# A change to a kernel

A Trainium2 kernel in raw Bass. Each change is traced through the code before it is run; then its result is given, and at the end why.

## The inputs

The reference program's inputs, by name, type and shape:

~~~text
L0_attn_inputs: float32 [32, 256, 128]
L0_attn_Wq: float32 [128, 64]
L0_attn_Wk: float32 [128, 64]
L0_attn_Wg1: float32 [128, 16]
L0_attn_Wg2: float32 [16, 64]
L0_attn_Wv: float32 [128, 128]
L0_attn_Wg: float32 [128, 128]
L0_attn_bg: float32 [128]
L0_attn_Wo: float32 [128, 128]
L0_ffn_router_w: float32 [8, 128]
L0_ffn_w1: float32 [8, 128, 256]
L0_ffn_w2: float32 [8, 256, 128]
~~~

## The kernel

This version passes the check below. Parts that the changes do not touch are left out, as marked.

~~~python
from contextlib import ExitStack
import concourse.bass as bass
from concourse import mybir
ALU = mybir.AluOpType
ACT = mybir.ActivationFunctionType
AX_X = mybir.AxisListType.X
F32 = mybir.dt.float32
F16 = mybir.dt.float16
U32 = mybir.dt.uint32
I32 = mybir.dt.int32
P = 128
TILES = 4
TOK = TILES * P
HEADS, DK, DV = 16, 4, 8
KW = HEADS * DK
SW = HEADS * DK * DV
EXPERTS = 8
FH = 2
GATE_NORM = 16.0
EPS = 1e-5
CQ, CK, CG, CV, CO, CR, CW = 0, 64, 128, 192, 320, 448, 456
PAIRS = [(a, c) for a in range(EXPERTS) for c in range(a + 1, EXPERTS)]
NC = len(PAIRS)
NT = 64
SLOTS = (NT * P + NC * (P - 1)) // P
SPARE = SLOTS - NT
REGION = NT * P + P
WORDS = 131
PA, PB, TOKEN = 128, 129, 130
RING = 10
FIRST_STEP = 3
LENT = 2
LAST_PASS_STEP = 15
GROUPS = 4
GT = NT // GROUPS
GB = GT // TILES
BACK = 4
def gla_moe_kernel(nc, x, Wq, Wk, Wg1, Wg2, Wv, Wg, bg, Wo, router_w, w1, w2, out):
    blocks = x.shape[0] * x.shape[1] // TOK
    assert blocks * TILES == NT
    slots = nc.dram_tensor("slots", [NC * REGION + SPARE * P, WORDS], F32)
    mixed = nc.dram_tensor("mixed", [NT * P, P], F32)
    xb = x.rearrange("(n s) (c p) d -> n c p s d", s=2, p=P)
    ob = out.rearrange("(n s) (c p) d -> n c p s d", s=2, p=P)
    gb = mixed.rearrange("(n s c p) d -> n c p s d", s=2, c=2, p=P)
    with ExitStack() as ctx:
        def sb(name, shape, dt=F32):
            return ctx.enter_context(nc.sbuf_tensor(name, shape, dt))
        def sem(name):
            return ctx.enter_context(nc.semaphore(name))
        def ps(name, shape=(P, 512), dt=F32):
            return ctx.enter_context(nc.psum_tensor(name, list(shape), dt))
        h_ps = [ps(f"h_ps{i}") for i in range(2)]
        y_ps = [ps(f"y_ps{i}") for i in range(2)]
        turn_ps = ps("turn_ps", (P, 1024), F16)
        state_ps = ps("state_ps")
        misc_ps = [ps(f"misc_ps{i}") for i in range(2)]
        logit_ps, route_ps = (h_ps[0], y_ps[0]), h_ps[1]
        xs = sb("xs", [P, NT, P])
        row = sb("row", [P, NT, WORDS])
        xt = [sb(f"xt{b}", [P, 2, TOK], F16) for b in range(blocks)]
        wall_hi, wall_lo = sb("wall_hi", [P, CW], F16), sb("wall_lo", [P, CW], F16)
        w1_hi = [sb(f"w1_hi{f}", [P, EXPERTS * P], F16) for f in range(FH)]
        w1_lo = [sb(f"w1_lo{f}", [P, EXPERTS * P], F16) for f in range(FH)]
        w2_sb = [sb(f"w2_sb{f}", [P, EXPERTS * P]) for f in range(FH)]
        wo = sb("wo", [P, P])
        ident, ident16 = sb("ident", [P, P]), sb("ident16", [P, P], F16)
        tri, decay_sum, same_head = sb("tri", [P, P]), sb("decay_sum", [P, P]), sb("same_head", [P, 2, P])
        ones16, late_half, early_half = sb("ones16", [P, P], F16), sb("late_half", [P, 1]), sb("early_half", [P, 1])
        bg_two, ones_two = sb("bg_two", [2, P], F16), sb("ones_two", [2, P], F16)
        minus_half = sb("minus_half", [P, GT])
        expert_at, row_at, pad_at = sb("expert_at", [1, 2 * P], I32), sb("row_at", [1, P], I32), sb("pad_at", [1, NC], I32)
        place_u = sb("place_u", [P, NT], U32)
        proj = [sb(f"proj{i}", [P, TILES, CR]) for i in range(2)]
        q_dec, k_dec = sb("q_dec", [P, TILES, KW]), sb("k_dec", [P, TILES, KW])
        kg_neg, log_g = sb("kg_neg", [P, TILES, KW]), sb("log_g", [P, TILES, KW])
        e_pos, e_neg = sb("e_pos", [P, TILES, KW]), sb("e_neg", [P, TILES, KW])
        o_var, o_r = sb("o_var", [P, TILES * HEADS]), sb("o_r", [P, TILES * HEADS])
        o_ve, o_ln = sb("o_ve", [P, TILES * HEADS]), sb("o_ln", [P, TILES * HEADS])
        span_dec, past, q_turned = sb("span_dec", [P, 1]), sb("past", [P, 2, P]), sb("q_turned", [P, P])
        kv = [sb(f"kv{i}", [P, SW]) for i in range(4)]
        gate_t = sb("gate_t", [P, TILES, P])
        with ExitStack() as early:
            def eb(name, shape, dt=F32):
                return early.enter_context(nc.sbuf_tensor(name, shape, dt))
            w1_raw = eb("w1_raw", [P, EXPERTS, 256])
            wall = eb("wall", [P, CW])
            wg1_in, wg2_in, router_in = eb("wg1_in", [P, 16]), eb("wg2_in", [16, KW]), eb("router_in", [EXPERTS, P])
            wg1_t, vmean, bg_row = eb("wg1_t", [16, P]), eb("vmean", [P, HEADS]), eb("bg_row", [1, P])
            first_half = eb("first_half", [P, P])
            bg_hi, bg_lo = eb("bg_hi", [1, P], F16), eb("bg_lo", [1, P], F16)
            pad = eb("pad", [P, WORDS])
            stats = [eb(f"stats{i}", [P, GT, 6]) for i in range(2)]
            mean_sum, mean_gap, var_sum, gap_sq, var_all, var_eps = (
                eb(n, [P, GT]) for n in ("mean_sum", "mean_gap", "var_sum", "gap_sq", "var_all", "var_eps"))
            rstd, shift = [eb(f"rstd{i}", [P, GT]) for i in range(2)], [eb(f"shift{i}", [P, GT]) for i in range(2)]
            xn = [eb(f"xn{i}", [P, TILES, P]) for i in range(4)]
            rev, code28, iota_p = eb("rev", [P, EXPERTS]), eb("code28", [P, NC]), eb("iota_p", [P, 1])
            step_a, step_b, full = eb("step_a", [P, NC]), eb("step_b", [P, NC]), eb("full", [NC, NT])
            before, upto = eb("before", [P, P], F16), eb("upto", [NC, 2 * NC], F16)
            token = eb("token", [P, NT], I32)
            logit, hit, hit_w, pick = (eb(n, [P, GT, EXPERTS]) for n in ("logit", "hit", "hit_w", "pick"))
            max1, max2, rank1, rank2, gap, gap_t, first, rank_a, rank_b, code, prod_a, share = (
                eb(n, [P, GT]) for n in ("max1", "max2", "rank1", "rank2", "gap", "gap_t", "first", "rank_a", "rank_b",
                                         "code", "prod_a", "share"))
            is_pair, upto_now = eb("is_pair", [P, GT, NC], F16), eb("upto_now", [P, GT, NC], F16)
            group, seen = eb("group", [P, GB + 1, NC], F16), eb("seen", [P, NC], F16)
            class_at, class_row, class_col = eb("class_at", [P, NC]), eb("class_row", [P, NC]), eb("class_col", [NC, 1])
            count, fills, tiles_of, tiles_row, pad_f = (
                eb("count", [NC, 1]), eb("fills", [NC, NT]), eb("tiles_of", [NC, 1]), eb("tiles_row", [NC, P], F16),
                eb("pad_f", [NC, 1]))
            group_base, place = eb("group_base", [P, GB, NC]), eb("place", [P, GT, NC])
            place_f = eb("place_f", [P, GT])
            ended, skip, took_a, took_b, took_r = (eb(n, [P, NC]) for n in ("ended", "skip", "took_a", "took_b", "took_r"))
            row_sum, expert_f = eb("row_sum", [P, 1]), eb("expert_f", [P, 3])
        slot = [sb(f"slot{i}", [P, WORDS]) for i in range(RING)]
        slot_t = [sb(f"slot_t{i}", [P, 2 * P], F16) for i in range(3)]
        h_act = [sb(f"h_act{i}", [P, 512]) for i in range(3)]
        ya = [sb(f"ya{i}", [P, P]) for i in range(2)]
        mix = [sb(f"mix{i}", [P, 2, P]) for i in range(2)]
        mix_t = [sb(f"mix_t{i}", [P, 2, P]) for i in range(2)]
        silu = [sb(f"silu{i}", [P, 2, P]) for i in range(RING // 2)]
        qs = [sb(f"qs{i}", [P, SW]) for i in range(2)]
        o, o_sq = sb("o", [P, TILES, P]), sb("o_sq", [P, TILES, P])
        o_n, go = sb("o_n", [P, TILES, P]), sb("go", [P, TILES, P])
        gate = [sb(f"gate{i}", [P, TILES, P]) for i in range(2)]
        go_t = sb("go_t", [P, TOK])
        back = [sb(f"back{i}", [P, TILES, P]) for i in range(BACK)]
        x_loaded = [sem(f"x_loaded{b}") for b in range(blocks)]
        w_small, w1_loaded, w2_loaded, pad_stored = sem("w_small"), sem("w1_loaded"), sem("w2_loaded"), sem("pad_stored")
        consts, pad_made, tokens_made, w1_high, w1_split = (
            sem("consts"), sem("pad_made"), sem("tokens_made"), sem("w1_high"), sem("w1_split"))
        wprep, wprep_pe, split_done, bg_split = sem("wprep"), sem("wprep_pe"), sem("split_done"), sem("bg_split")
        bias_ready = sem("bias_ready")
        ln_step, rstd_done, shift_done, hi_done, lo_done = (
            sem("ln_step"), sem("rstd_done"), sem("shift_done"), sem("hi_done"), sem("lo_done"))
        xn_done, stats_done = sem("xn_done"), sem("stats_done")
        xt_turned, xt_done, logits_done = sem("xt_turned"), sem("xt_done"), sem("logits_done")
        route, table, gap_done, gap_t_done = sem("route"), sem("table"), sem("gap_done"), sem("gap_t_done")
        counted, totals_done, tiles_counted, fills_summed, experts_known, experts_turned, table_done, places_done = (
            sem("counted"), sem("totals_done"), sem("tiles_counted"), sem("fills_summed"), sem("experts_known"),
            sem("experts_turned"), sem("table_done"), sem("places_done"))
        pads_known, tokens_kept = sem("pads_known"), sem("tokens_kept")
        sent = [sem(f"sent{b}") for b in range(blocks)]
        proj_done, proj_copied = sem("proj_done"), sem("proj_copied")
        kg_neg_done, kg_exp_done, kg_ln_done, log_g_done = (
            sem("kg_neg_done"), sem("kg_exp_done"), sem("kg_ln_done"), sem("log_g_done"))
        decay_done, e_done, q_done, k_done = sem("decay_done"), sem("e_done"), sem("q_done"), sem("k_done")
        kv_done, state_done = sem("kv_done"), sem("state_done")
        past_summed, past_done, q_turned_done, crossed, cross_added = (
            sem("past_summed"), sem("past_done"), sem("q_turned_done"), sem("crossed"), sem("cross_added"))
# ... lines 152 to 155 left out
        go_turned, go_t_done, wo_done, attn_done = sem("go_turned"), sem("go_t_done"), sem("wo_done"), sem("attn_done")
        slot_loaded = [sem(f"slot_loaded{i}") for i in range(RING)]
        slot_turned, slot_t_done, up_done, gelu_done, down_done = (
            sem("slot_turned"), sem("slot_t_done"), sem("up_done"), sem("gelu_done"), sem("down_done"))
        ya_done, mix_done, mix_t_done, silu_done = sem("ya_done"), sem("mix_done"), sem("mix_t_done"), sem("silu_done")
        mixed_out = [sem(f"mixed_out{i}") for i in range(RING)]
        back_loaded, gated_back, summed, stored = (
            [sem(f"back_loaded{i}") for i in range(BACK)], [sem(f"gated_back{i}") for i in range(BACK)], sem("summed"),
            sem("stored"))
        PROJ_SLOTS = (0, 1, 4, 5)
        STATE_SLOTS = (0, 2, 3, 4)
        PAIRS_OF_SLOTS = (SLOTS + 1) // 2
        STEPS = blocks + 2
        CONSTS = 45
        def wait(eng, s, value):
            if value > 0:
                eng.wait_ge(s, value)
        def units(step, e, ahead):
            u = 8 * (step - FIRST_STEP) + e + ahead
            return u if 0 <= u < SLOTS else None
        def last_pass(step, e):
            def due(b):
                return max(8 * LAST_PASS_STEP + b // 2, 8 * (b + 3))
            return [b for b in range(blocks) if min(due(b), 8 * STEPS - 1) == 8 * step + e]
        def last_of_pair(v):
            return min(2 * v + 2, SLOTS)
        def row_hi(t):
            return row[:, t, 0:P // 2].bitcast(F16)
        def row_lo(t):
            return row[:, t, P // 2:P].bitcast(F16)
        def lent(b):
            return 1 <= b < LENT
        ROUTE = 33
        LAST_UNIT_STEP = FIRST_STEP + (SLOTS + 7) // 8
        block = ctx.enter_context(nc.Block())
        @block.sync
        def _(sp):
            def load_x(b):
                for c in range(2):
                    t = TILES * b + 2 * c
                    sp.dma_start(xs[:, t:t + 2, :], xb[b, c]).then_inc(x_loaded[b], 16)
            load_x(0)
            for dst, src in ((wall[:, CQ:CQ + KW], Wq), (wall[:, CK:CK + KW], Wk), (wall[:, CV:CV + P], Wv),
                             (wall[:, CO:CO + P], Wg), (wg1_in[:, :], Wg1), (wg2_in[:, :], Wg2),
                             (router_in[:, :], router_w), (wo[:, :], Wo),
                             (bg_row[:, :], bg.rearrange("(a n) -> a n", a=1))):
                sp.dma_start(dst, src).then_inc(w_small, 16)
            for b in range(1, blocks):
                load_x(b)
            sp.dma_start(w1_raw[:, :, :], w1.rearrange("e d f -> d e f")).then_inc(w1_loaded, 16)
            for f in range(FH):
                sp.dma_start(w2_sb[f][:, :].rearrange("p (e d) -> p e d", d=P),
                             w2[:, f * P:(f + 1) * P, :].rearrange("e p d -> p e d")).then_inc(w2_loaded, 16)
            sp.wait_ge(bg_split, 2)
            sp.dma_start(bg_two[0:1, :], bg_hi[:, :]).then_inc(bias_ready, 16)
            sp.dma_start(bg_two[1:2, :], bg_lo[:, :]).then_inc(bias_ready, 16)
            sp.wait_ge(pad_made, 2)
            for i in range(SPARE):
                sp.dma_start(slots[NC * REGION + i * P:NC * REGION + (i + 1) * P, :], pad[:, :]).then_inc(pad_stored, 16)
            sp.wait_ge(pads_known, 1)
            for c in range(NC):
                at = sp.value_load(pad_at[0:1, c:c + 1], min_val=0, max_val=NC * REGION - P)
                sp.dma_start(slots[bass.ds(at, P), :], pad[:, :]).then_inc(pad_stored, 16)
            sp.wait_ge(table_done, 1)
            sp.wait_ge(pad_stored, 16 * (SPARE + NC))
            for b in range(blocks):
                sp.wait_ge(sent[b], 16 * TILES)
            for u in range(SLOTS):
                wait(sp, mixed_out[u % RING], 16 * (u // RING))
                at = sp.value_load(row_at[0:1, u:u + 1], min_val=0, max_val=NC * REGION + (SPARE - 1) * P)
                sp.dma_start(slot[u % RING][:, :], slots[bass.ds(at, P), :]).then_inc(slot_loaded[u % RING], 16)
            for i in range(RING):
                sp.wait_ge(mixed_out[i], 16 * ((SLOTS - i + RING - 1) // RING))
            def load_back(b):
                wait(sp, summed, b - BACK + 1)
                for c in range(2):
                    sp.dma_start(back[b % BACK][:, 2 * c:2 * c + 2, :], gb[b, c]).then_inc(back_loaded[b % BACK], 16)
            def store(b):
                sp.wait_ge(summed, b + 1)
                for c in range(2):
                    t = TILES * b + 2 * c
                    sp.dma_start(ob[b, c], xs[:, t:t + 2, :]).then_inc(stored, 16)
            for b in range(blocks + BACK):
                if b >= BACK:
                    store(b - BACK)
                if b < blocks:
                    load_back(b)
            sp.wait_ge(stored, 16 * 2 * blocks)
        def outer(eng, b, i):
            if i == 0:
                wait(eng, k_done, b + 1)
                wait(eng, state_done, 4 * b)
            kk = k_dec[:, i, :].rearrange("p (h a k) -> p h a k", h=HEADS, a=1).broadcast_to([P, HEADS, DV, DK])
            vv = proj[b % 2][:, i, CV:CV + P].rearrange("p (h v a) -> p h v a", h=HEADS, a=1).broadcast_to([P, HEADS, DV, DK])
            eng.tensor_tensor(kv[i][:, :].rearrange("p (h v k) -> p h v k", h=HEADS, v=DV), kk, vv,
                              ALU.mult).then_inc(kv_done, 1)
        def key_decay(eng, b):
            wait(eng, e_done, 3 * b + 3)
            wait(eng, past_summed, b)
            wait(eng, kv_done, 4 * b)
            eng.tensor_tensor(k_dec[:, :, :], proj[b % 2][:, :, CK:CK + KW], e_neg[:, :, :], ALU.mult).then_inc(k_done, 1)
        def query_decay(eng, b):
            wait(eng, qs_done, 4 * b)
            eng.tensor_tensor(q_dec[:, :, :], proj[b % 2][:, :, CQ:CQ + KW], e_pos[:, :, :], ALU.mult).then_inc(q_done, 1)
        def gate_out(eng, m):
            wait(eng, o_n_done, m + 1)
            wait(eng, gate_done, m + 1)
            wait(eng, go_turned, m)
            eng.tensor_tensor(go[:, :, :], o_n[:, :, :], gate[m % 2][:, :, :], ALU.mult).then_inc(go_done, 1)
        def gate_back(eng, b):
            eng.wait_ge(attn_done, b + 1)
            eng.wait_ge(back_loaded[b % BACK], 16 * 2 * (b // BACK + 1))
            eng.tensor_tensor(back[b % BACK][:, :, :], back[b % BACK][:, :, :], row[:, TILES * b:TILES * b + TILES, 0:P],
                              ALU.mult).then_inc(gated_back[b % BACK], 1)
        @block.gpsimd
        def _(pool):
# ... lines 272 to 278 left out
            pool.memset(seen[:, :], 0.0).then_inc(consts, 1)
            pool.iota(class_at[:, :], [[REGION, NC]], base=-1, channel_multiplier=0,
                      allow_small_or_imprecise_dtypes=True).then_inc(consts, 1)
            pool.iota(class_col[:, :], [[0, 1]], base=0, channel_multiplier=REGION,
                      allow_small_or_imprecise_dtypes=True).then_inc(consts, 1)
            pool.iota(rev[:, :], [[-1, EXPERTS]], base=EXPERTS, channel_multiplier=0,
                      allow_small_or_imprecise_dtypes=True).then_inc(consts, 1)
            pool.iota(code28[:, :], [[1, NC]], base=1 - NC, channel_multiplier=0,
                      allow_small_or_imprecise_dtypes=True).then_inc(consts, 1)
            pool.iota(iota_p[:, :], [[0, 1]], base=0, channel_multiplier=1,
                      allow_small_or_imprecise_dtypes=True).then_inc(consts, 1)
            pool.iota(full[:, :], [[P, NT]], base=0, channel_multiplier=0,
                      allow_small_or_imprecise_dtypes=True).then_inc(consts, 1)
            made += 8
            pool.wait_ge(consts, made)
            for m, op, base_, rows, cols, n, fill in (
# ... lines 295 to 298 left out
                    (before, ALU.is_ge, -1, -1, 1, P, 0.0)):
                pool.affine_select(out=m[:, :], in_=m[:, :], compare_op=op, fill=fill, base=base_,
                                   pattern=[[cols, n]], channel_multiplier=rows).then_inc(consts, 1)
                made += 1
            for s, base_ in ((0, 0), (1, -KW)):
                m = same_head[:, s, :]
                pool.affine_select(out=m, in_=m, compare_op=ALU.is_ge, fill=0.0, base=base_,
                                   pattern=[[-DK, HEADS], [0, DV]], channel_multiplier=1).then_inc(consts, 1)
                made += 1
            for half, base_ in ((upto[:, 0:NC], 0), (upto[:, NC:2 * NC], -1)):
                pool.affine_select(out=half, in_=half, compare_op=ALU.is_ge, fill=0.0, base=base_,
                                   pattern=[[1, NC]], channel_multiplier=-1).then_inc(consts, 1)
                made += 1
            for i in range(NC - 1):
                (a0, c0), (a1, c1) = PAIRS[i], PAIRS[i + 1]
                if a1 != a0:
                    pool.memset(step_a[:, i:i + 1], float(P * (a1 - a0))).then_inc(consts, 1)
                    pool.memset(step_b[:, i:i + 1], float(P * (c1 - c0))).then_inc(consts, 1)
                    made += 2
            pool.memset(step_b[:, NC - 1:NC], 0.0).then_inc(consts, 1)
            made += 1
            pool.wait_ge(consts, made)
            for s, base_ in ((0, DK - 1), (1, KW + DK - 1)):
                m = same_head[:, s, :]
                pool.affine_select(out=m, in_=m, compare_op=ALU.is_ge, fill=0.0, base=base_,
                                   pattern=[[DK, HEADS], [0, DV]], channel_multiplier=-1).then_inc(consts, 1)
                made += 1
            assert made == CONSTS, made
            def rstd_of(g):
                wait(pool, ln_step, 6 * g + 6)
                wait(pool, xn_done, GB * (g - 1))
                pool.tensor_tensor(rstd[g % 2][:, :], var_eps[:, :], minus_half[:, :], ALU.pow).then_inc(rstd_done, 1)
            def send(g, first_tile, last_tile):
                pool.wait_ge(places_done, g + 1)
                for t in range(GT * g + first_tile, GT * g + last_tile):
                    pool.indirect_dma_start(slots[:, :], bass.IndirectOffsetOnAxis(place_u[:, t:t + 1], 0), row[:, t, :],
                                            None).then_inc(sent[t // TILES], 16)
            pool.iota(token[:, :], [[TOK, blocks], [P, 2], [2 * P, 2]], base=0, channel_multiplier=1).then_inc(tokens_made, 1)
            rstd_of(0)
            pool.wait_ge(pad_made, 1)
            pool.iota(pad[:, TOKEN:TOKEN + 1].bitcast(I32), [[0, 1]], base=NT * P, channel_multiplier=0).then_inc(pad_made, 1)
            rstd_of(1)
            send(0, 0, GT // 2)
            rstd_of(2)
            send(0, GT // 2, GT)
            send(1, 0, GT // 2)
            rstd_of(3)
            send(1, GT // 2, GT)
            for f in range(FH):
                pool.wait_ge(w1_high, f + 1)
                pool.tensor_tensor(w1_lo[f][:, :].rearrange("p (e n) -> p e n", n=P), w1_raw[:, :, f * P:(f + 1) * P],
                                   w1_hi[f][:, :].rearrange("p (e n) -> p e n", n=P), ALU.subtract).then_inc(w1_split, 1)
            send(2, 0, GT)
            key_decay(pool, 0)
            query_decay(pool, 0)
            for i in range(TILES):
                outer(pool, 0, i)
            send(3, 0, GT)
            def send_back(u):
                wait(pool, silu_done, u // 2 + 1)
                pool.indirect_dma_start(mixed[:, :], bass.IndirectOffsetOnAxis(slot[u % RING][:, TOKEN:TOKEN + 1].bitcast(U32), 0),
                                        silu[u // 2 % (RING // 2)][:, u % 2, :], None, bounds_check=NT * P - 1,
                                        oob_is_err=False).then_inc(mixed_out[u % RING], 16)
            for k in range(STEPS):
                for e in range(8):
                    u = units(k, e, -4)
                    if u is not None:
                        send_back(u)
                    if LENT <= k - 1 < blocks and e < 2:
                        outer(pool, k - 1, 2 + e)
                    if LENT <= k - 1 < blocks and e == 7:
                        gate_out(pool, k - 1)
                    if LENT <= k < blocks and e == 6:
                        key_decay(pool, k)
                        outer(pool, k, 0)
                        query_decay(pool, k)
                    if LENT <= k < blocks and e == 7:
                        outer(pool, k, 1)
                    for b in last_pass(k, e):
                        if b % 2 == 1:
                            gate_back(pool, b)
        @block.scalar
        def _(act):
            def high(b):
                wait(act, xn_done, b + 1)
                act.activation(row[:, TILES * b:TILES * b + TILES, 0:P // 2].bitcast(F16), xn[b % 4][:, :, :],
                               ACT.Copy).then_inc(hi_done, 1)
            def normal(b):
                wait(act, shift_done, b // GB + 1)
                wait(act, lo_done, b - 3)
                for j in range(TILES):
                    t = b % GB * TILES + j
                    i = act.activation(xn[b % 4][:, j, :], xs[:, TILES * b + j, :], ACT.Identity,
                                       bias=shift[b // GB % 2][:, t:t + 1], scale=rstd[b // GB % 2][:, t:t + 1])
                i.then_inc(xn_done, 1)
            def gap_tanh(g):
                act.wait_ge(gap_done, g + 1)
                wait(act, route, ROUTE * (g - 1) + 19)
                act.activation(gap_t[:, :], gap[:, :], ACT.Tanh, scale=0.5).then_inc(gap_t_done, 1)
            def keep_turned(b):
                wait(act, xt_turned, b + 1)
                act.activation(xt[b][:, :, :].rearrange("p c t -> p (c t)"), turn_ps[:, :], ACT.Copy).then_inc(xt_done, 1)
            def copy_proj(n, i):
                wait(act, proj_done, 4 * n + i + 1)
                wait(act, kv_done, 4 * (n - 2) + i + 1)
                if i == 0:
                    wait(act, gate_done, n - 1)
                    wait(act, q_done, n - 1)
                    wait(act, log_g_done, n - 1)
                act.activation(proj[n % 2][:, i, :], misc_ps[i % 2][:, 0:CR], ACT.Copy).then_inc(proj_copied, 1)
            def exponentials(m, b, n):
                act.preload_act_table_set("natural_log_exp_and_others")
                if m is not None:
                    wait(act, o_ve_done, m + 1)
                    wait(act, o_r_done, m)
                    act.activation(o_ln[:, :], o_ve[:, :], ACT.Ln).then_inc(o_ln_done, 1)
                if n is not None:
                    wait(act, kg_neg_done, n + 1)
                    wait(act, kg_ln_done, n)
                    act.activation(kg_neg[:, :, :], kg_neg[:, :, :], ACT.Exp).then_inc(kg_exp_done, 1)
                if b is not None:
                    wait(act, decay_done, b + 1)
                    wait(act, q_done, b)
# ... lines 422 to 425 left out
                    act.activation(span_dec[:, :], misc_ps[0][:, TILES * KW:TILES * KW + 1], ACT.Exp,
                                   scale=1.0 / GATE_NORM).then_inc(e_done, 1)
                if m is not None:
                    wait(act, o_ln_done, m + 1)
                    wait(act, o_n_done, m)
                    act.activation(o_r[:, :], o_ln[:, :], ACT.Exp, scale=-0.5).then_inc(o_r_done, 1)
                if n is not None:
                    wait(act, kg_exp_done, n + 1)
                    act.activation(kg_neg[:, :, :], kg_neg[:, :, :], ACT.Ln, bias=1.0).then_inc(kg_ln_done, 1)
            def gelu(u):
                wait(act, up_done, u + 1)
                wait(act, down_done, u - 2)
                act.activation(h_act[u % 3][:, :], h_ps[u % 2][:, :], ACT.Gelu).then_inc(gelu_done, 1)
            def weigh_first(u):
                wait(act, down_done, u + 1)
                wait(act, mix_done, u - 1)
                act.activation(ya[u % 2][:, :], y_ps[u % 2][:, 0:P], ACT.Copy,
                               scale=slot[u % RING][:, PA:PA + 1]).then_inc(ya_done, 1)
            def silu_tanh(v):
                wait(act, mix_done, last_of_pair(v))
                wait(act, silu_done, v - 1)
                n = last_of_pair(v) - 2 * v
                act.activation(mix_t[v % 2][:, 0:n, :], mix[v % 2][:, 0:n, :], ACT.Tanh, scale=0.5).then_inc(mix_t_done, 1)
            def turned_query(b):
                wait(act, past_summed, b + 1)
                wait(act, crossed, b)
                act.activation(q_turned[:, :], misc_ps[1][:, P:2 * P], ACT.Copy).then_inc(q_turned_done, 1)
            def step(k):
                for e in range(8):
                    if units(k, e, 0) is not None:
                        gelu(units(k, e, 0))
                    if units(k, e, -1) is not None:
                        weigh_first(units(k, e, -1))
                    u = units(k, e, -2)
                    if u is not None and (u % 2 == 1 or u == SLOTS - 1):
                        silu_tanh(u // 2)
                    if 1 <= k <= blocks and e == 0:
                        turned_query(k - 1)
                    if 1 <= k <= blocks and e == 6:
# ... lines 465 to 467 left out
                        wait(act, o_var_done, m)
                        act.activation(o_sq[:, :, :], o[:, :, :], ACT.Square).then_inc(o_sq_done, 1)
                    if 2 <= k <= blocks + 1:
                        m = k - 2
                        if e == 2:
                            wait(act, go_turned, m + 1)
                            wait(act, wo_done, m)
                            act.activation(go_t[:, :], misc_ps[0][:, :], ACT.Copy).then_inc(go_t_done, 1)
                        if e == 6:
                            wait(act, wo_done, m + 1)
# ... lines 478 to 488 left out
                    if e == 6 and k <= blocks:
                        exponentials(k - 1 if k >= 1 else None, k if k < blocks else None, k + 1 if k + 1 < blocks else None)
            for b in range(blocks + 1):
                if b < blocks:
# ... lines 493 to 505 left out
                if b == 15:
                    exponentials(None, None, 0)
            for k in range(STEPS):
                step(k)
        @block.vector
        def _(dve):
            def split_small():
                dve.wait_ge(w_small, 16 * 9)
                dve.tensor_reduce(vmean[:, :], wall[:, CV:CV + P].rearrange("p (h v) -> p h v", v=DV), AX_X,
                                  ALU.add).then_inc(wprep, 1)
                dve.tensor_scalar(wall[:, CK:CK + KW], wall[:, CK:CK + KW], DK ** -0.5, None, ALU.mult).then_inc(wprep, 1)
                dve.tensor_copy(bg_hi[:, :], bg_row[:, :]).then_inc(bg_split, 1)
                dve.wait_ge(consts, CONSTS)
# ... lines 519 to 536 left out
            def stats_of(b):
                dve.wait_ge(x_loaded[b], 16 * 2)
                for j in range(TILES):
                    i = dve.bn_stats(stats[b // GB % 2][:, b % GB * TILES + j, :], xs[:, TILES * b + j, :])
                i.then_inc(stats_done, 1)
# ... lines 542 to 556 left out
            def shift_of(g):
                wait(dve, rstd_done, g + 1)
                wait(dve, xn_done, GB * (g - 1))
                dve.scalar_tensor_tensor(out=shift[g % 2][:, :], in0=mean_sum[:, :], scalar=-0.5, in1=rstd[g % 2][:, :],
                                         op0=ALU.mult, op1=ALU.mult).then_inc(shift_done, 1)
            def low(b):
                wait(dve, hi_done, b + 1)
                dve.tensor_tensor(row[:, TILES * b:TILES * b + TILES, P // 2:P].bitcast(F16), xn[b % 4][:, :, :],
                                  row[:, TILES * b:TILES * b + TILES, 0:P // 2].bitcast(F16), ALU.subtract).then_inc(lo_done, 1)
            def negative_abs(n):
                wait(dve, proj_copied, 4 * n + 4)
                wait(dve, log_g_done, n)
                kg = proj[n % 2][:, :, CG:CG + KW]
                dve.scalar_tensor_tensor(out=kg_neg[:, :, :], in0=kg, scalar=-1.0, in1=kg, op0=ALU.mult,
                                         op1=ALU.min).then_inc(kg_neg_done, 1)
            def over(t, n):
                return t.rearrange("p (t a) -> p t a", a=1).broadcast_to([P, GT, n])
# ... lines 574 to 649 left out
            def slot_table():
# ... lines 651 to 653 left out
                dve.tensor_tensor(pad_f[:, :], count[:, :], class_col[:, :], ALU.add).then_inc(table, 1)
                dve.tensor_scalar(fills[:, :], full[:, :], count[:, 0:1], None, ALU.is_lt).then_inc(table, 1)
                dve.wait_ge(table, 3)
                dve.tensor_reduce(tiles_of[:, :], fills[:, :], AX_X, ALU.add).then_inc(table, 1)
# ... lines 658 to 660 left out
                dve.tensor_copy(pad_at[:, :], route_ps[0:1, 0:NC]).then_inc(pads_known, 1)
                dve.tensor_scalar(ended[:, :], route_ps[:, 64:64 + NC], iota_p[:, 0:1], None, ALU.is_le).then_inc(table, 1)
                dve.tensor_scalar(skip[:, :], route_ps[:, 64 + NC:64 + 2 * NC], float(P), float(REGION), ALU.mult,
                                  ALU.add).then_inc(table, 1)
                dve.wait_ge(table, 6)
# ... lines 666 to 680 left out
                dve.tensor_copy(expert_at[0:1, 0:P], route_ps[0:1, P:2 * P])
                dve.tensor_scalar(expert_at[0:1, P:2 * P], route_ps[0:1, 2 * P:3 * P], float(P), None,
                                  ALU.add).then_inc(table_done, 1)
            def log_gate(b):
                wait(dve, kg_ln_done, b + 1)
                wait(dve, decay_done, b)
                dve.scalar_tensor_tensor(out=log_g[:, :, :], in0=proj[b % 2][:, :, CG:CG + KW], scalar=0.0,
                                         in1=kg_neg[:, :, :], op0=ALU.min, op1=ALU.subtract).then_inc(log_g_done, 1)
            def past_of(b):
                wait(dve, past_summed, b + 1)
                wait(dve, q_turned_done, b + 1)
                wait(dve, e_done, 3 * b + 3)
                wait(dve, crossed, b)
                dve.scalar_tensor_tensor(out=past[:, :, :], in0=misc_ps[1][:, 0:P].rearrange("p (a d) -> p a d", a=1).broadcast_to([P, 2, P]),
                                         scalar=span_dec[:, 0:1], in1=same_head[:, :, :],
                                         op0=ALU.mult, op1=ALU.mult).then_inc(past_done, 1)
            def add_cross(b):
                wait(dve, crossed, b + 1)
                wait(dve, o_done, 4 * b + 4)
                dve.tensor_tensor(o[:, 2:TILES, :], o[:, 2:TILES, :],
                                  misc_ps[1][:, 0:2 * P].rearrange("p (s d) -> p s d", s=2), ALU.add).then_inc(cross_added, 1)
            def read_state(b, i):
                wait(dve, o_done, 4 * b + i - 1)
                wait(dve, state_done, 4 * b + i + 1)
                wait(dve, q_done, b + 1)
                qq = q_dec[:, i, :].rearrange("p (h a k) -> p h a k", h=HEADS, a=1).broadcast_to([P, HEADS, DV, DK])
                dve.tensor_tensor(qs[i % 2][:, :].rearrange("p (h v k) -> p h v k", h=HEADS, v=DV),
                                  state_ps[:, :].rearrange("p (h v k) -> p h v k", h=HEADS, v=DV), qq,
                                  ALU.mult).then_inc(qs_done, 1)
            def sum_keys(b, i):
                wait(dve, qs_done, 4 * b + i + 1)
                if i == 0:
                    wait(dve, o_n_done, b)
                dve.tensor_reduce(o[:, i, :].rearrange("p (h v) -> p h v", h=HEADS),
                                  qs[i % 2][:, :].rearrange("p (h v k) -> p h v k", h=HEADS, v=DV), AX_X,
                                  ALU.add).then_inc(o_done, 1)
            def head_var(b):
                wait(dve, o_sq_done, b + 1)
                wait(dve, o_ln_done, b)
                dve.tensor_reduce(o_var[:, :], o_sq[:, :, :].rearrange("p t (h v) -> p (t h) v", v=DV), AX_X,
                                  ALU.add).then_inc(o_var_done, 1)
                wait(dve, o_var_done, b + 1)
                dve.tensor_scalar(o_ve[:, :], o_var[:, :], 16.0 / DV, 16.0 * EPS, ALU.mult,
                                  ALU.add).then_inc(o_ve_done, 1)
            def gate_silu(b):
                wait(dve, gate_t_done, b + 1)
                wait(dve, go_done, b - 1)
                dve.scalar_tensor_tensor(out=gate[b % 2][:, :, :], in0=gate_t[:, :, :], scalar=1.0, in1=proj[b % 2][:, :, CO:CO + P],
                                         op0=ALU.add, op1=ALU.mult).then_inc(gate_done, 1)
            def gated(b):
                wait(dve, o_r_done, b + 1)
                wait(dve, go_done, b)
                dve.tensor_tensor(o_n[:, :, :].rearrange("p t (h v) -> p (t h) v", v=DV),
                                  o[:, :, :].rearrange("p t (h v) -> p (t h) v", v=DV),
                                  o_r[:, :].rearrange("p (h a) -> p h a", a=1).broadcast_to([P, TILES * HEADS, DV]),
                                  ALU.mult).then_inc(o_n_done, 1)
            def add_back(b):
                if b % 2 == 0:
                    gate_back(dve, b)
                dve.wait_ge(gated_back[b % BACK], b // BACK + 1)
                tiles = slice(TILES * b, TILES * b + TILES)
                dve.tensor_tensor(xs[:, tiles, :], xs[:, tiles, :], back[b % BACK][:, :, :], ALU.add).then_inc(summed, 1)
            def keep_slot(u):
                wait(dve, slot_turned, u + 1)
                wait(dve, up_done, u - 2)
                dve.tensor_copy(slot_t[u % 3][:, :], turn_ps[:, 0:2 * P]).then_inc(slot_t_done, 1)
            def add_second(u):
                v = u // 2
                wait(dve, ya_done, u + 1)
                wait(dve, silu_done, v - 1)
                dve.scalar_tensor_tensor(out=mix[v % 2][:, u % 2, :], in0=y_ps[u % 2][:, P:2 * P],
                                         scalar=slot[u % RING][:, PB:PB + 1], in1=ya[u % 2][:, :], op0=ALU.mult,
                                         op1=ALU.add).then_inc(mix_done, 1)
            def silu_of(v):
                wait(dve, mix_t_done, v + 1)
                n = last_of_pair(v) - 2 * v
                for u in range(2 * v, 2 * v + n):
                    wait(dve, mixed_out[u % RING], 16 * (u // RING))
                dve.scalar_tensor_tensor(out=silu[v % (RING // 2)][:, 0:n, :], in0=mix_t[v % 2][:, 0:n, :], scalar=1.0,
                                         in1=mix[v % 2][:, 0:n, :], op0=ALU.add, op1=ALU.mult).then_inc(silu_done, 1)
            dve.memset(pad[:, :], 0.0).then_inc(pad_made, 1)
            for b in range(GB):
                stats_of(b)
                if b == 1:
                    split_small()
            spread(0)
            shift_of(0)
            for b in range(blocks):
                g = b // GB
                if b % GB == 0 and g >= 1:
                    spread(g)
                    shift_of(g)
                low(b)
                if b + GB < blocks:
                    stats_of(b + GB)
                if b == 3:
                    dve.wait_ge(tokens_made, 1)
                    dve.tensor_copy(row[:, :, TOKEN:TOKEN + 1].bitcast(I32).rearrange("p t a -> p (t a)"),
                                    token[:, :]).then_inc(tokens_kept, 1)
                if b == 14:
                    negative_abs(0)
                if b % GB == 0 and g >= 1:
                    top_two(g - 1)
                if b % GB == 1 and g >= 1:
                    places(g - 1)
# ... lines 786 to 790 left out
            for k in range(STEPS):
                for e in range(8):
                    if units(k, e, 2) is not None:
                        keep_slot(units(k, e, 2))
                    if units(k, e, -1) is not None:
                        add_second(units(k, e, -1))
                    u = units(k, e, -3)
                    if u is not None and (u % 2 == 1 or u == SLOTS - 1):
                        silu_of(u // 2)
                    if 1 <= k and k + 1 < blocks and e == 6:
# ... lines 801 to 830 left out
        def _(pe):
# ... lines 832 to 837 left out
            def three(dst, a_hi, a_lo, b_hi, b_lo, stop=True):
                pe.matmul(dst, a_hi, b_hi, start=True, stop=False)
                pe.matmul(dst, a_hi, b_lo, start=False, stop=False)
                return pe.matmul(dst, a_lo, b_hi, start=False, stop=stop)
            def turn_x(b):
                wait(pe, lo_done, b + 1)
                wait(pe, xt_done, b)
                for c, part in enumerate((row_hi, row_lo)):
                    for j in range(TILES):
                        i = pe.transpose(turn_ps[:, c * TOK + j * P:c * TOK + (j + 1) * P], part(TILES * b + j), ident16[:, :])
                i.then_inc(xt_turned, 1)
            def logits(b):
                wait(pe, xt_done, b + 1)
                wait(pe, route, ROUTE * (b // GB - 2) + 6)
                for j in range(TILES):
                    c, t = slice(j * P, (j + 1) * P), TILES * b + j
                    i = three(logit_ps[b // GB % 2][:, t % GT * EXPERTS:(t % GT + 1) * EXPERTS], xt[b][:, 0, c], xt[b][:, 1, c], wall_hi[:, CR:CW],
                              wall_lo[:, CR:CW])
                i.then_inc(logits_done, 1)
            def project(n, i):
# ... lines 858 to 870 left out
                dst = misc_ps[i % 2]
                three(dst[:, 0:CR], xt[n][:, 0, c], xt[n][:, 1, c], wall_hi[:, 0:CR], wall_lo[:, 0:CR], stop=False)
                pe.matmul(dst[:, CO:CO + P], ones_two[:, :], bg_two[:, :], start=False, stop=True).then_inc(proj_done, 1)
            def count_group(g):
                wait(pe, route, ROUTE * g + 27)
                pe.matmul(route_ps[:, 0:NC], before[:, :], group[:, GB, :], start=True, stop=False)
                pe.matmul(route_ps[:, 0:NC], ones16[:, :], seen[:, :], start=False, stop=True).then_inc(counted, 1)
            def tile_table():
                pe.wait_ge(route, ROUTE * (GROUPS - 1) + 29)
                pe.matmul(route_ps[0:NC, 32:33], seen[:, :], ones16[:, 0:1], start=True, stop=True).then_inc(totals_done, 1)
                pe.wait_ge(tiles_counted, 1)
                pe.matmul(route_ps[0:1, 0:NC], pad_f[:, :], ident[0:NC, 0:NC], start=True, stop=True)
                pe.matmul(route_ps[:, 64:64 + 2 * NC], tiles_row[:, :], upto[:, :], start=True, stop=True).then_inc(fills_summed, 1)
                pe.wait_ge(experts_known, 1)
                for i in range(3):
                    m = pe.matmul(route_ps[0:1, (1 + i) * P:(2 + i) * P], expert_f[:, i:i + 1], ident[:, :], start=True, stop=True)
                m.then_inc(experts_turned, 1)
            def states(b, i):
                wait(pe, kv_done, 4 * b + i + 1)
                wait(pe, qs_done, 4 * b + i)
                pe.matmul(state_ps[:, :], tri[:, :], kv[i][:, :], start=True, stop=True).then_inc(state_done, 1)
            def decay(b):
# ... lines 893 to 899 left out
                for s in range(2):
                    dst = misc_ps[0][s * KW:(s + 1) * KW, TILES * KW:TILES * KW + 1]
                    pe.matmul(dst, log_g[:, s, :], late_half[:, :], start=True, stop=False)
                    i = pe.matmul(dst, log_g[:, 2 + s, :], early_half[:, :], start=False, stop=True)
                i.then_inc(decay_done, 1)
            def past_sums(b):
                wait(pe, k_done, b + 1)
                wait(pe, q_done, b + 1)
                if b >= 2:
                    wait(pe, attn_done, b - 1)
                elif b + 1 < blocks:
                    wait(pe, proj_copied, 4 * (b + 1) + 4)
                for s in range(2):
                    pe.matmul(misc_ps[1][s * KW:(s + 1) * KW, 0:P], k_dec[:, s, :], proj[b % 2][:, s, CV:CV + P],
                              start=True, stop=True)
                pe.transpose(misc_ps[1][:, P:2 * P], q_dec[:, 2:TILES, :].rearrange("p t k -> p (t k)"), ident[:, :]).then_inc(past_summed, 1)
            def cross(b):
                wait(pe, past_done, b + 1)
                wait(pe, q_turned_done, b + 1)
                if b + 2 < blocks:
                    wait(pe, proj_copied, 4 * (b + 2) + 2)
                pe.matmul(misc_ps[1][:, 0:2 * P], q_turned[:, :], past[:, :, :].rearrange("p s d -> p (s d)"), start=True,
                          stop=True).then_inc(crossed, 1)
            def turn_slot(u):
                wait(pe, slot_loaded[u % RING], 16 * (u // RING + 1))
                wait(pe, slot_t_done, u)
                for c in range(2):
                    i = pe.transpose(turn_ps[:, c * P:(c + 1) * P], slot[u % RING][:, c * P // 2:(c + 1) * P // 2].bitcast(F16),
                                     ident16[:, :])
                i.then_inc(slot_turned, 1)
            experts = {}
            def read_experts(u):
                experts[u] = [pe.value_load(expert_at[0:1, i * P + u:i * P + u + 1], min_val=0, max_val=P * (EXPERTS - 1))
                              for i in range(2)]
            def up(u):
                wait(pe, slot_t_done, u + 1)
                wait(pe, gelu_done, u - 1)
                xh, xl = slot_t[u % 3][:, 0:P], slot_t[u % 3][:, P:2 * P]
                for i in range(2):
                    for f in range(FH):
                        w = bass.ds(experts[u][i], P)
                        dst = h_ps[u % 2][:, (2 * i + f) * P:(2 * i + f + 1) * P]
                        pe.matmul(dst, w1_hi[f][:, w], xh, start=True, stop=False)
                        pe.matmul(dst, w1_hi[f][:, w], xl, start=False, stop=False)
                        m = pe.matmul(dst, w1_lo[f][:, w], xh, start=False, stop=True)
                m.then_inc(up_done, 1)
            def down(u):
                wait(pe, gelu_done, u + 1)
                wait(pe, mix_done, u - 1)
                for i in range(2):
                    for f in range(FH):
                        m = pe.matmul(y_ps[u % 2][:, i * P:(i + 1) * P], h_act[u % 3][:, (2 * i + f) * P:(2 * i + f + 1) * P],
                                      w2_sb[f][:, bass.ds(experts[u][i], P)], start=(f == 0), stop=(f == FH - 1))
                m.then_inc(down_done, 1)
            def step(k):
                for e in range(8):
                    if k == FIRST_STEP - 1 and e == 6:
                        pe.wait_ge(table_done, 1)
                        pe.wait_ge(w1_split, 2)
                        pe.wait_ge(w2_loaded, 16 * FH)
                    if units(k, e, 2) is not None:
                        turn_slot(units(k, e, 2))
                        read_experts(units(k, e, 2))
                    if units(k, e, 0) is not None:
                        up(units(k, e, 0))
                    if units(k, e, -1) is not None:
                        down(units(k, e, -1))
                    if 1 <= k <= blocks and e == 0:
# ... lines 968 to 974 left out
                    if 2 <= k <= blocks + 1:
                        m = k - 2
                        if e == 2:
# ... lines 978 to 983 left out
                            for j in range(TILES):
                                i = pe.transpose(misc_ps[0][:, j * P:(j + 1) * P], go[:, j, :], ident[:, :])
                            i.then_inc(go_turned, 1)
                        if e == 6:
# ... lines 988 to 1017 left out
_INS = ['L0_attn_inputs', 'L0_attn_Wq', 'L0_attn_Wk', 'L0_attn_Wg1', 'L0_attn_Wg2', 'L0_attn_Wv', 'L0_attn_Wg',
        'L0_attn_bg', 'L0_attn_Wo', 'L0_ffn_router_w', 'L0_ffn_w1', 'L0_ffn_w2']
_OUTS = [((32, 256, 128), 'float32')]
def kernel(**inputs):
# ... lines 1022 to 1027 left out
    for name in _INS:
        a = _np.ascontiguousarray(inputs[name])
        arrays[f"in_{name}_dram"] = a
        args.append(nc.dram_tensor(f"in_{name}_dram", a.shape, _mybir.dt.from_np(a.dtype), kind="ExternalInput").ap())
    for i, (shape, dtype) in enumerate(_OUTS):
        dt = _mybir.dt.from_np(_np.dtype(dtype))
        args.append(nc.dram_tensor(f"out_{i}_dram", shape, dt, kind="ExternalOutput").ap())
# ... lines 1035 to 1039 left out
~~~

## The check

Each version is built for the chip and then run in the instruction-level simulator with its race detector on. The run must end, and the outputs must be finite and agree with the reference within bounds. A version can fail by a data race, a semaphore race, a deadlock, NaN or inf, wrong values, a read of memory that it has not written, or a refusal by the build. The simulator fills memory that was never written with NaN and refuses most reads of bytes that still belong to an earlier tile.

## Change 1, to the kernel above

~~~diff
--- before.py
+++ after.py
@@ -28,6 +28,7 @@
 WORDS = 131
 PA, PB, TOKEN = 128, 129, 130
 RING = 10
+PADS = NC + RING + 4
 FIRST_STEP = 3
 LENT = 2
 LAST_PASS_STEP = 15
@@ -39,10 +40,10 @@
     blocks = x.shape[0] * x.shape[1] // TOK
     assert blocks * TILES == NT
     slots = nc.dram_tensor("slots", [NC * REGION + SPARE * P, WORDS], F32)
-    mixed = nc.dram_tensor("mixed", [NT * P, P], F32)
+    mixed = nc.dram_tensor("mixed", [NT * P + PADS * P, P], F32)
     xb = x.rearrange("(n s) (c p) d -> n c p s d", s=2, p=P)
     ob = out.rearrange("(n s) (c p) d -> n c p s d", s=2, p=P)
-    gb = mixed.rearrange("(n s c p) d -> n c p s d", s=2, c=2, p=P)
+    gb = mixed[0:NT * P, :].rearrange("(n s c p) d -> n c p s d", s=2, c=2, p=P)
     with ExitStack() as ctx:
         def sb(name, shape, dt=F32):
             return ctx.enter_context(nc.sbuf_tensor(name, shape, dt))
@@ -89,7 +90,6 @@
             wg1_t, vmean, bg_row = eb("wg1_t", [16, P]), eb("vmean", [P, HEADS]), eb("bg_row", [1, P])
             first_half = eb("first_half", [P, P])
             bg_hi, bg_lo = eb("bg_hi", [1, P], F16), eb("bg_lo", [1, P], F16)
-            pad = eb("pad", [P, WORDS])
             stats = [eb(f"stats{i}", [P, GT, 6]) for i in range(2)]
             mean_sum, mean_gap, var_sum, gap_sq, var_all, var_eps = (
                 eb(n, [P, GT]) for n in ("mean_sum", "mean_gap", "var_sum", "gap_sq", "var_all", "var_eps"))
@@ -113,6 +113,7 @@
             place_f = eb("place_f", [P, GT])
             ended, skip, took_a, took_b, took_r = (eb(n, [P, NC]) for n in ("ended", "skip", "took_a", "took_b", "took_r"))
             row_sum, expert_f = eb("row_sum", [P, 1]), eb("expert_f", [P, 3])
+            pad = eb("pad", [P, PADS, WORDS])
         slot = [sb(f"slot{i}", [P, WORDS]) for i in range(RING)]
         slot_t = [sb(f"slot_t{i}", [P, 2 * P], F16) for i in range(3)]
         h_act = [sb(f"h_act{i}", [P, 512]) for i in range(3)]
@@ -211,11 +212,11 @@
             sp.dma_start(bg_two[1:2, :], bg_lo[:, :]).then_inc(bias_ready, 16)
             sp.wait_ge(pad_made, 2)
             for i in range(SPARE):
-                sp.dma_start(slots[NC * REGION + i * P:NC * REGION + (i + 1) * P, :], pad[:, :]).then_inc(pad_stored, 16)
+                sp.dma_start(slots[NC * REGION + i * P:NC * REGION + (i + 1) * P, :], pad[:, NC + i % (PADS - NC), :]).then_inc(pad_stored, 16)
             sp.wait_ge(pads_known, 1)
             for c in range(NC):
                 at = sp.value_load(pad_at[0:1, c:c + 1], min_val=0, max_val=NC * REGION - P)
-                sp.dma_start(slots[bass.ds(at, P), :], pad[:, :]).then_inc(pad_stored, 16)
+                sp.dma_start(slots[bass.ds(at, P), :], pad[:, c, :]).then_inc(pad_stored, 16)
             sp.wait_ge(table_done, 1)
             sp.wait_ge(pad_stored, 16 * (SPARE + NC))
             for b in range(blocks):
@@ -336,7 +337,8 @@
             pool.iota(token[:, :], [[TOK, blocks], [P, 2], [2 * P, 2]], base=0, channel_multiplier=1).then_inc(tokens_made, 1)
             rstd_of(0)
             pool.wait_ge(pad_made, 1)
-            pool.iota(pad[:, TOKEN:TOKEN + 1].bitcast(I32), [[0, 1]], base=NT * P, channel_multiplier=0).then_inc(pad_made, 1)
+            pool.iota(pad[:, :, TOKEN:TOKEN + 1].bitcast(I32).rearrange("p j a -> p (j a)"), [[P, PADS]], base=NT * P,
+                      channel_multiplier=1).then_inc(pad_made, 1)
             rstd_of(1)
             send(0, 0, GT // 2)
             rstd_of(2)
@@ -357,8 +359,7 @@
             def send_back(u):
                 wait(pool, silu_done, u // 2 + 1)
                 pool.indirect_dma_start(mixed[:, :], bass.IndirectOffsetOnAxis(slot[u % RING][:, TOKEN:TOKEN + 1].bitcast(U32), 0),
-                                        silu[u // 2 % (RING // 2)][:, u % 2, :], None, bounds_check=NT * P - 1,
-                                        oob_is_err=False).then_inc(mixed_out[u % RING], 16)
+                                        silu[u // 2 % (RING // 2)][:, u % 2, :], None).then_inc(mixed_out[u % RING], 16)
             for k in range(STEPS):
                 for e in range(8):
                     u = units(k, e, -4)
@@ -758,7 +759,7 @@
                     wait(dve, mixed_out[u % RING], 16 * (u // RING))
                 dve.scalar_tensor_tensor(out=silu[v % (RING // 2)][:, 0:n, :], in0=mix_t[v % 2][:, 0:n, :], scalar=1.0,
                                          in1=mix[v % 2][:, 0:n, :], op0=ALU.add, op1=ALU.mult).then_inc(silu_done, 1)
-            dve.memset(pad[:, :], 0.0).then_inc(pad_made, 1)
+            dve.memset(pad[:, :, :], 0.0).then_inc(pad_made, 1)
             for b in range(GB):
                 stats_of(b)
                 if b == 1:
~~~

### Trace

1. The hunks in order.
- `PADS = NC + RING + 4` = 28 + 10 + 4 = 42.
- `mixed` grows to 8192 + 5376 = 13568 rows. `gb` views only the first 8192.
- `pad` goes from `[P, 131]` (524 B per partition) to `[P, 42, 131]` (22008 B), and moves from after `bg_lo` to the end of the `early` stack.
- The spare stores read `pad[:, NC + i % 14, :]`; the class stores read `pad[:, c, :]`. `pad_stored` counts are unchanged.
- The Pool iota writes 42 token words per partition.
- `send_back` loses `bounds_check` and `oob_is_err`.
- The DVE memset covers all of `pad`.

2. Are the indices in range? The iota gives 8192 + 128*j + p. First is 8192; a middle value (j=20, p=5) is 10757; the last is 8192 + 5248 + 127 = 13567. `mixed` has rows 0..13567. Real tokens are below 8192. The removed bound is covered by the new rows, and `gb` never reads rows above 8191, so padding rows are written and not read.

3. Can two padding scatters in flight name the same rows? SLOTS = (8192 + 3556)//128 = 91, SPARE = 27. Spare i and spare i+14 share a pad index. If they are slots u and u+14, the load of u+10 on SP waits `mixed_out[u % RING]`, and SP issues the load of u+14 later in the same stream. The scatter of u+14 follows its load, so it follows the completion of u. A class's 128 padding rows carry distinct tokens and belong to one class. No repeated index appears inside one scatter. How the table orders the spares is partly left out, but a distance of 14 or more is covered by that SP wait.

4. Who writes `pad` first? `dve.memset(pad[:, :, :], 0.0)` increments `pad_made` to 1, Pool waits for 1, writes the tokens and makes it 2, and SP waits for 2 before the first store. Every word of all 42 copies is covered. The iota's destination is SBUF, one strided column viewed as int32 like the existing form; its pattern `[[P, PADS]]` has 42 elements against 42. This closes.

5. Does it fit? Permanent tensors, per partition: `xs` 32768, `row` 33536, `xt` 32768, `wall_hi/lo` 1824, `w1_hi/lo` 8192, `w2_sb` 8192, `wo` through `place_u` 6072, `proj` 14336, the six decay tensors 6144, the `o_*` statistics 1024, `span_dec`/`past`/`q_turned` 1540, `kv` 8192, `gate_t` 2048: 156636 B.
Early, without `pad`: `w1_raw` through `bg_lo` 12960; statistics through `shift` 1408 (14368); `xn` 8192 (22560); `rev` through `token` 1252 (23812); `logit` group 2048, `max1` group 768, pairs 1792 (28420); `group` through `pad_f` 1088 (29508); `group_base`, `place`, `place_f` 2304 (31812); the rest 576 (32388). With `pad`: 54396.
Late tensors after the early stack closes: 49784. The peak is 156636 + 54396 = 211032 B. The Trainium skill's SBUF page gives about 208 KiB usable, 212992 B. The margin is about 1,800 B, and rounding the small tensors up to 32 B costs about 500 B. It fits.

6. What do the late tensors put on top of `pad`? The early stack closes before `slot` is allocated, and early plus late plus permanent exceed SBUF, so they share bytes. Taking the stack as reused from its start, `pad` occupies 32388..54396. Late offsets: `slot` 0, `slot_t` 5240, `h_act` 6776, `ya` 12920, `mix` 13944, `mix_t` 15992, `silu` 18040, `qs` 23160, `o` 27256, `o_sq` 29304, `o_n` 31352, `go` 33400, `gate` 35448..39544, `go_t` 39544..41592, `back` 41592..49784. So the class copies 0..27 (32388..47060) lie under the tail of `o_n`, `go`, `gate`, `go_t` and part of `back`. The old `pad` (12960..13484) lay mostly under `ya`.

7. Was the old overlap ordered? `weigh_first` writes `ya` after `down_done`, hence after `slot_loaded`; SP issues slot loads only after `sp.wait_ge(pad_stored, 16 * (SPARE + NC))`. That chain closed it, and it serves `ya` alone.

8. Are the new overlaps ordered? The class stores are issued after `sp.wait_ge(pads_known, 1)`, which DVE raises inside `slot_table`; they read `pad` until `pad_stored` reaches 16 * 55 = 880. The only printed consumer of `pad_stored` is SP. The other engines learn of it through `slot_loaded`, first at the PE's `turn_slot(0)`: units(2, 6, 2) = 8*(2-3)+6+2 = 0, so step 2, e = 6.
`go_t` is written by ACT at k = 2, e = 2 for m = 0: `wait(act, go_turned, m + 1)`, `wait(act, wo_done, m)` with m = 0 (no wait), then the Copy to `go_t`. `go_turned` comes from the PE's transposes of `go` at k = 2, e = 2, before the PE's e = 6 in program order. So `go(0)`, and the `gate(0)` and `o_n(0)` that `gate_out` reads, are all written before any engine has met `slot_loaded[0]`.

9. Do the printed waits of those writers help? `gate_silu(0)` waits `gate_t_done` ≥ 1 only (`go_done` is at -1). `gated(0)` waits `o_r_done` ≥ 1; `gate_out(0)` waits `o_n_done` and `gate_done`. None carries `pad_stored`. Even if `slot_table` precedes these writes on DVE, `pads_known` only lets SP start: issue is not completion, and the DMA page says only the full semaphore count means the data landed. If `slot_table` comes later, the writes destroy token words before the stores read them. Both arrangements leave the pair unordered.

10. Is a hidden wait possible? The placement of `slot_table` and the DVE step body (801 to 830) are left out, as are the PE lines before the `go` transposes. No printed writer of `gate`, `o_n`, `go` or `go_t` has one, and the diff adds none.

11. `back`: its loads come on SP after the wait on `pad_stored` in the same stream, so that overlap closes. The 14 spare copies lie at 47060 and above, under `back` only or beyond it, and also close.

12. Weighing: space, indices, initialisation and scatter order hold. The first fault expected is the unordered overlap of `pad` class copies, read by SP's stores, with `gate`, `o_n`, `go` and `go_t` of block 0, which the race detector should report. Clobbered tokens would be the later symptom. The remaining doubt is a left-out wait.

Verdict before the run: it fails with a data race (chance of passing: 14 in 100).

### Result

The version read memory that it had not written, or went out of bounds.

~~~text
RuntimeError: Attempt to read data for sbuf tensor pad (id: 142) accessed memory that's potentially conflicting with
  - gate0 (line 49, 
~~~

## Trying a fix

Steps 6 to 9 found this fault: the read of `pad` (id 142) is a class store, and `gate0`, the one conflicting tensor shown before the message is cut, already owns those bytes. Only late tensors written after `slot_loaded`, or `back`, may lie over `pad`.

~~~diff
--- before.py
+++ after.py
@@ -118,8 +118,4 @@
         slot_t = [sb(f"slot_t{i}", [P, 2 * P], F16) for i in range(3)]
         h_act = [sb(f"h_act{i}", [P, 512]) for i in range(3)]
-        ya = [sb(f"ya{i}", [P, P]) for i in range(2)]
-        mix = [sb(f"mix{i}", [P, 2, P]) for i in range(2)]
-        mix_t = [sb(f"mix_t{i}", [P, 2, P]) for i in range(2)]
-        silu = [sb(f"silu{i}", [P, 2, P]) for i in range(RING // 2)]
         qs = [sb(f"qs{i}", [P, SW]) for i in range(2)]
         o, o_sq = sb("o", [P, TILES, P]), sb("o_sq", [P, TILES, P])
@@ -127,4 +123,8 @@
         gate = [sb(f"gate{i}", [P, TILES, P]) for i in range(2)]
         go_t = sb("go_t", [P, TOK])
+        ya = [sb(f"ya{i}", [P, P]) for i in range(2)]
+        mix = [sb(f"mix{i}", [P, 2, P]) for i in range(2)]
+        mix_t = [sb(f"mix_t{i}", [P, 2, P]) for i in range(2)]
+        silu = [sb(f"silu{i}", [P, 2, P]) for i in range(RING // 2)]
         back = [sb(f"back{i}", [P, TILES, P]) for i in range(BACK)]
         x_loaded = [sem(f"x_loaded{b}") for b in range(blocks)]
~~~

`qs` through `go_t` now span 12920..31352, below `pad` at 32388. Over `pad` lie only `mix`, `mix_t`, `silu` and `back`, whose writers follow the wait on `pad_stored`. Space is unchanged. The new risk is `qs` through `go_t` over `stats`, `xn` and the routing tables. `low` waits for the last `xn` readers, and the routing work likely ends before `read_state(0)`, since the passing layout already put `qs` over `upto`. A left-out order is the remaining doubt. Chance of passing: 80 in 100.

The patched version passed the check.

The run confirms that reordering the late tensors ends the refused read. It does not show `slot_table`'s place: the forecast's routing order guesses at left-out lines. The patched version was not run on a chip. The cause's "Only late tensors written after `slot_loaded`, or `back`, may lie over `pad`" is false: a wait on `pad_stored` ahead of `gate_silu(0)` and the other early writers would do too, provided that `slot_table`, whose place is left out, comes before that wait on DVE; otherwise the wait would never end. The forecast's "`low` waits for the last `xn` readers" is also inexact: `low` waits for the ACT reader `high`, and is itself the last reader. The patch cures the fault and gives up no overlap or part of the change.

## Why change 1 failed

The deciding rule is the check's refusal of a read of bytes that belong to another tile: its text prints the case of an earlier tile, and here the owner is a later one. Before the change, `pad` lay under `ya` and the tail of `h_act`, behind `slot_loaded`. A chip could be harmed (not run): the Trainium skill's DMA page says only the full increment shows completion, so stores could copy gate values as padding and scatter indices.

The trace in hindsight. Steps 6 to 9 reached the real cause and the tensor the message names; their byte offsets recount correctly as plain sums of sizes, before rounding up to 32 B. The last sentence of step 9, "Both arrangements leave the pair unordered", is false: if `slot_table` comes later on DVE, program order and `pads_known` put the DVE writes of `gate` and `o_n` before the stores, so those pairs do not race and the stores read overwritten bytes. Step 7's "it serves `ya` alone" is too narrow: the same chain also comes before the writers of `mix`, `mix_t` and `silu`, which is what the patch uses.

Step 12 went wrong in the class: "which the race detector should report. Clobbered tokens would be the later symptom." It assumed, without testing, that an unordered pair is reported as a race first. The check has a separate refusal, "a read of bytes that still belong to an earlier tile", and step 9 already described the sequence that leads to it: writes arriving "before the stores read them".

The printed code does not fix which side runs first, so a data race stayed open but should not have been ranked above the refused read unexamined. The patched version's pass bears out the closings in steps 2 to 5 and showed no second fault.

To carry over. When a scratch tensor in a freed stack grows or moves, list by byte every later tensor on top of it, and find for each first writer what orders it after the last use of the shared bytes: a semaphore chain or an explicit drain, and for SP's stores of `pad` here, a chain that starts from their full completion count. If none exists, test the ownership refusal as well as the race.
